# A change to a kernel

A Trainium2 kernel in raw Bass. Each change is traced through the code before it is run; then its result is given, and at the end why.

## The inputs

From the reference program:

~~~python
kernel_name = 'mk_gnn_preln_d1_gnn_r8_e9d974'
_drawn_inputs = setup_inputs
def setup_inputs(seed: int=0):
    np.random.seed(seed)
    _w = jnp.asarray
    def _rec_inputs():
        import jax
        import jax.numpy as jnp
        _gk = jax.random.key(seed)
        x = -0.0002928 + 1 * jax.random.normal(jax.random.fold_in(_gk, 1), (1250, 512), jnp.float32)
        _s = jax.random.randint(jax.random.fold_in(_gk, 2), (20000,), 0, 1250, jnp.int32)
        _d = jax.random.randint(jax.random.fold_in(_gk, 3), (20000,), 0, 1250, jnp.int32)
        _loop = jnp.arange(1250, dtype=jnp.int32)
        src = jnp.concatenate([_s, _d, _loop])
        dst = jnp.concatenate([_d, _s, _loop])
        _o = jnp.argsort(dst, stable=True)
        src = src[_o]
        dst = dst[_o]
        return (x, src, dst)
    x, src, dst = _rec_inputs()
    def _L0_gnn_setup():
        import jax, jax.numpy as jnp
        import numpy as np
        N, IN_DIM, OUT_DIM, H = (1024, 512, 512, 4)
        E = 16384
        HC = H * OUT_DIM
        key = jax.random.key(seed)
        ks = jax.random.split(key, 12)
        s = 1.0 / np.sqrt(IN_DIM)
        return {'x': jax.random.normal(ks[0], (N, IN_DIM), dtype=jnp.float32), 'edge_index': jax.random.randint(ks[1], (2, E), 0, N, dtype=jnp.int64), 'Wq': jax.random.normal(ks[2], (IN_DIM, HC), dtype=jnp.float32) * s, 'bq': jnp.zeros((HC,), dtype=jnp.float32), 'Wk': jax.random.normal(ks[3], (IN_DIM, HC), dtype=jnp.float32) * s, 'bk': jnp.zeros((HC,), dtype=jnp.float32), 'Wv': jax.random.normal(ks[4], (IN_DIM, HC), dtype=jnp.float32) * s, 'bv': jnp.zeros((HC,), dtype=jnp.float32), 'Wskip': jax.random.normal(ks[5], (IN_DIM, HC), dtype=jnp.float32) * s, 'bskip': jnp.zeros((HC,), dtype=jnp.float32), 'Wlin': jax.random.normal(ks[6], (HC, OUT_DIM), dtype=jnp.float32) / np.sqrt(HC), 'blin': jnp.zeros((OUT_DIM,), dtype=jnp.float32), 'gamma': jnp.ones((OUT_DIM,), dtype=jnp.float32), 'beta': jnp.zeros((OUT_DIM,), dtype=jnp.float32)}
    _L0_gnn_all = _L0_gnn_setup()
    _L0_gnn_in = {k: v for k, v in _L0_gnn_all.items() if k in ('Wq', 'bq', 'Wk', 'bk', 'Wv', 'bv', 'Wskip', 'bskip', 'Wlin', 'blin', 'gamma', 'beta')}
    del _L0_gnn_all
    return {'x': x, 'src': src, 'dst': dst, 'L0_gnn_Wq': _L0_gnn_in['Wq'], 'L0_gnn_bq': _L0_gnn_in['bq'], 'L0_gnn_Wk': _L0_gnn_in['Wk'], 'L0_gnn_bk': _L0_gnn_in['bk'], 'L0_gnn_Wv': _L0_gnn_in['Wv'], 'L0_gnn_bv': _L0_gnn_in['bv'], 'L0_gnn_Wskip': _L0_gnn_in['Wskip'], 'L0_gnn_bskip': _L0_gnn_in['bskip'], 'L0_gnn_Wlin': _L0_gnn_in['Wlin'], 'L0_gnn_blin': _L0_gnn_in['blin'], 'L0_gnn_gamma': _L0_gnn_in['gamma'], 'L0_gnn_beta': _L0_gnn_in['beta']}
def setup_inputs(seed=0):
    import zlib
    import numpy as np
    out = dict(_drawn_inputs(seed))
    spreads = {'L0_gnn_bq': (0.0, 0.8),
     'L0_gnn_bk': (0.0, 0.8),
     'L0_gnn_bv': (0.0, 0.1),
     'L0_gnn_bskip': (0.0, 0.1),
     'L0_gnn_blin': (0.0, 0.1),
     'L0_gnn_gamma': (1.0, 0.2),
     'L0_gnn_beta': (0.0, 0.1)}
    factors = {}
    for name, (base, spread) in spreads.items():
        noise = np.random.default_rng([zlib.crc32(name.encode()), seed]).standard_normal(out[name].shape)
        drawn = base * np.exp(spread * noise) if base else spread * noise
        out[name] = jnp.asarray(drawn.astype(out[name].dtype))
    for name, factor in factors.items():
        out[name] = (out[name] * factor).astype(out[name].dtype)
    return out
~~~

## The kernel

This version passes the check below. Parts that the changes do not touch are left out, as marked.

~~~python
from contextlib import ExitStack
import concourse.bass as bass
from concourse import mybir
F32 = mybir.dt.float32
F32R = mybir.dt.float32r
F16 = mybir.dt.float16
I16 = mybir.dt.int16
I32 = mybir.dt.int32
ALU = mybir.AluOpType
ACT = mybir.ActivationFunctionType
AX_X = mybir.AxisListType.X
RMAX = bass.bass_isa.ReduceOp.max
P = 128
N = 1250
D = 512
H = 4
KT = D // P
NT = (N + P - 1) // P
NP = NT * P
LAST = N - (NT - 1) * P
E = 41250
EP = 125
CH = E // EP
J = 10
PARTS = 2
JP = J // PARTS
TB = 3
CB = CH // TB
DIV_SHIFT = 14
DIV = (1 << DIV_SHIFT) // J + 1
assert all((n * DIV) >> DIV_SHIFT == n // J for n in range(CH + J)) and (CH + J) * DIV < 1 << 24
SLOTS = 2
WIN_SLOTS = SLOTS + 2
WIN = 32
NW = NP // WIN
SB = (N + 3) // 4
SBP = SB + SB % 2
SCALE = float(D) ** -0.5
BIG = 1e30
COUNT_SCALE = 4.0
NONE = 2.0 ** -60
NONE_SCALE = 2e28
EPS = 1e-5
CH_N = [(0, 512), (512, 1024), (1024, N)]
X_PARTS = [(0, NT // 2), (NT // 2, NT - 1)]
TG = [(0, 4), (4, 8), (8, NT)]
def rows_of(s):
    return P if s < NT - 1 else LAST
def three(nc, out, l_hi, l_lo, r_hi, r_lo, start, stop):
    nc.tensor.matmul(out, l_hi, r_hi, start=start, stop=False, skip_group_check=True)
    nc.tensor.matmul(out, l_hi, r_lo, start=False, stop=False, skip_group_check=True)
    return nc.tensor.matmul(out, l_lo, r_hi, start=False, stop=stop, skip_group_check=True)
QM, KM, VM, LM, SM = range(5)
NAMES = ("Wq", "Wk", "Wv", "Wl", "Ws")
PAIR = {QM: 0, KM: 1, VM: 2, LM: 3, SM: 2}
WORK = ([("M", 0)], [("M", 1), ("M", 2)], [("M", 3)], [("uw", 0)], [("A", 0)], [("A", 1), ("A", 2)],
        [("A", 3), ("turn", 0)], [("vs", 0)], [("B", 0), ("B", 1)], [("B", 2), ("B", 3)])
RAW = {KM: (1, 3, 0), QM: (1, 3, 1), LM: (1, 3, 2), VM: (0, 2, 0), SM: (0, 2, 1)}
SPLIT = {1: ((VM, 0),), 2: ((LM, 0),), 4: ((KM, 1),), 7: ((SM, 0),), 8: ((QM, 1),)}
FETCH = {0: ((VM, 0), (LM, 0)), 2: ((SM, 0),), 3: ((KM, 1),), 6: ((QM, 1),)}
IN_BANKS = [(kind, m) for work in WORK for kind, m in work if kind != "B"]
WH = NW // H
TILE_WINS = P // WIN
UNROLL = 2
MOST_GROUPS = NW * (CH // J)
def fold_and_count(nc, io, keep, dram, sem):
    with ExitStack() as ctx:
        sb = lambda name, shape, dt: ctx.enter_context(nc.sbuf_tensor(name, shape, dt))
        raw = [sb(f"raw{j}", [P, KT, D], F32) for j in range(2)]
        w_hi = [keep["m_hi"]] + [sb(f"w_hi{m}", [P, KT, D], F32R) for m in range(1, 4)]
        w_lo = [keep["m_lo"]] + [sb(f"w_lo{m}", [P, KT, D], F32R) for m in range(1, 4)]
        o_hi, o_lo = keep["a_hi"], keep["a_lo"]
        xs = sb("xs", [P, NT, D], F32)
        zero = sb("zero_r", [P, D], F32R)
        ones = sb("ones", [P, P], F32)
        zero16 = sb("zero16", [EP, SB], F16)
# ... lines 77 to 105 left out
        with ExitStack() as early:
            tmp = lambda name, dt: early.enter_context(nc.sbuf_tensor(name, [EP, CH], dt))
            src_i, dst_i, dw_i = (tmp(name, I32) for name in ("src_i", "dst_i", "dw_i"))
            srcf, dstf, dwf, blk = (tmp(name, F32) for name in ("srcf", "dstf", "dwf", "blk"))
        hot_key = sb("hot_key", [EP, SLOTS, J, P], F16)
        hot_col = sb("hot_col", [EP, SLOTS, J, SBP], F16)
        flat = xs[:, :, :].rearrange("p t d -> p (t d)")
        logs = [flat[:, s * 4 * SB:(s + 1) * 4 * SB] for s in range(2)]
        uw_rows = flat[0:4, 8 * SB:8 * SB + D]
        vs_rows = flat[0:4, 8 * SB + D:8 * SB + 2 * D]
        prod = [ctx.enter_context(nc.psum_tensor(f"prod{j}", [P, D], F32)) for j in range(2)]
        bps = [ctx.enter_context(nc.psum_tensor(f"bps{m}", [P, D], F32)) for m in range(KT)]
        wbank = [ctx.enter_context(nc.psum_tensor(f"wbank{k}", [P, D], F32)) for k in range(2)]
        win = [b[:, 0:SB] for b in wbank]
        dots = wbank[0][:, 448:448 + H]
        hps = [b[:, :].rearrange("p (c n) -> p c n", c=KT) for b in prod + bps[:2]]
        gps = [bps[b][0:CB, 0:EP] for b in range(TB)]
        edges_in, bias_in, row_in = sem("edges_in"), sem("bias_in"), sem("row_in")
        x_in = [sem(f"x_in{k}") for k in range(len(X_PARTS) + 1)]
# ... lines 125 to 128 left out
                                                         sem("vals_done"), sem("rng_done"))
        vs_turn, vs_cleared, dve_turn = sem("vs_turn"), sem("vs_cleared"), sem("dve_turn")
        stats_done, var_done, std_done, norm_done = sem("stats_done"), sem("var_done"), sem("std_done"), sem("norm_done")
        h_done, ht_done, ht_hi, ht_lo = sem("h_done"), sem("ht_done"), sem("ht_hi_done"), sem("ht_lo_done")
        w_hi_done = [sem(f"w_hi_done{m}") for m in range(5)]
        w_lo_done = [sem(f"w_lo_done{m}") for m in range(5)]
        eye_added = sem("eye_added")
        bias_ready, dots_done = sem("bias_ready"), sem("dots_done")
# ... lines 137 to 145 left out
        logs_done, masked = sem("logs_done"), sem("masked")
# ... lines 147 to 149 left out
        def schedule():
            for hh in range(UNROLL):
                for i in range(WH):
                    yield hh * WH + i, hh, i
        TILES = UNROLL * WH // TILE_WINS
        SLOT_USES = (TILES + 1) // 2, TILES // 2
        MASK_AT = {min(TILE_WINS * (tile + 1) + 1, UNROLL * WH - 1): tile for tile in range(TILES)}
        def slot_uses(rd, tile):
            return SLOT_USES[tile % 2] * rd + tile // 2
        def raw_uses(h, m):
            return RAW[m][1] * h + RAW[m][2]
        def of_head(rd, hh, following):
            h = UNROLL * rd + hh + following
            return h, (h % H if following and hh == UNROLL - 1 else h)
        def quarters(h, kind, m):
            return 8 * h + (0 if kind == "M" else 4) + m
        def in_bank(hh, kind, m):
            n = len(IN_BANKS) * hh + IN_BANKS.index((kind, m))
            return prod[n % 2], n
        PER_ROUND = UNROLL * len(IN_BANKS)
        def done_before(h, kind=None, m=0):
            return len(IN_BANKS) * (h + 1) + (IN_BANKS.index((kind, m)) + 1 if kind else 0)
# ... lines 172 to 215 left out
            def iota(out, pattern, base=0, step=0):
                nc.gpsimd.iota(out, pattern=pattern, base=base, channel_multiplier=step,
                               allow_small_or_imprecise_dtypes=True).then_inc(consts, 1)
# ... lines 219 to 230 left out
            def split_lo(h, m):
                pool.wait_ge(w_hi_done[m], h + 1)
                nc.gpsimd.tensor_tensor(w_lo[PAIR[m]][:, :, :], raw[RAW[m][0]][:, :, :],
                                        w_hi[PAIR[m]][:, :, :].bitcast(F32), ALU.subtract).then_inc(w_lo_done[m], 1)
                pool.wait_ge(w_lo_done[m], h + 1)
                pool.sem_inc(raw_free[RAW[m][0]], 1)
# ... lines 237 to 247 left out
        def _(act):
            def split_hi(h, m):
                act.wait_ge(raw_in[RAW[m][0]], 16 * raw_uses(h, m) + 16)
                if m in (QM, KM):
                    act.wait_ge(prod_done, done_before(h - 1, "uw"))
                elif m == SM:
                    act.wait_ge(prod_done, done_before(h, "A", KT - 1))
                else:
                    act.wait_ge(b_part, h + 1)
                if m == LM:
                    act.wait_ge(eye_added, h + 1)
                nc.scalar.copy(w_hi[PAIR[m]][:, :, :], raw[RAW[m][0]][:, :, :]).then_inc(w_hi_done[m], 1)
            def store(taken, lows, m, to):
                act.wait_ge(prod_hi, taken)
                act.wait_ge(prod_lo, lows)
                act.dma_start(to(0)[:, m, :], o_hi[:, m, :].bitcast(F32)).then_inc(stored[m], 16)
                act.dma_start(to(1)[:, m, :], o_lo[:, m, :].bitcast(F32)).then_inc(stored[m], 16)
            def take_product(rd, hh, kind, m):
                bank, n = in_bank(hh, kind, m)
                act.wait_ge(prod_done, done_before(UNROLL * rd) + n + 1)
                act.wait_ge(stored[m], 32 * (2 * (UNROLL * rd + hh) + (kind == "A")) + 32)
                nc.scalar.copy(o_hi[:, m, :], bank[:, :]).then_inc(prod_hi, 1)
            act.sem_inc(logs_done, 2)
            for m in range(KT):
# ... lines 272 to 274 left out
            nc.scalar.activation(std[:, :], std[:, :], ACT.Sqrt).then_inc(std_done, 1)
            act.wait_ge(norm_done, 1)
            for t in range(NT):
                nc.scalar.activation(xs[:, t, :], xs[:, t, :], ACT.Relu, bias=nmr[:, t:t + 1],
                                     scale=rstd[:, t:t + 1]).then_inc(h_done, 1)
                if t >= 1:
                    act.wait_ge(ht_done, t)
                    nc.scalar.copy(keep["hT_hi"][:, :, (t - 1) * P:t * P], hps[(t - 1) % len(hps)]).then_inc(ht_hi, 1)
            act.wait_ge(ht_done, NT)
            nc.scalar.copy(keep["hT_hi"][:, :, (NT - 1) * P:NP], hps[(NT - 1) % len(hps)]).then_inc(ht_hi, 1)
            split_hi(0, QM)
            act.wait_ge(tiny_done, 1)
            act.wait_ge(bias_ready, 1)
            with act.Fori(0, H // UNROLL) as rd:
                pending = []
                act.wait_ge(prod_done, done_before(UNROLL * rd))
                act.sem_inc(act_turn, 1)
                nc.scalar.copy(bias_now[:, :, :, :], bias_r[:, bass.ds(UNROLL * KT * rd, UNROLL * KT)]).then_inc(now_ready, 1)
                for wi, hh, i in schedule():
                    h = UNROLL * rd + hh
# ... lines 295 to 313 left out
                        if kind in "MA":
                            take_product(rd, hh, kind, m)
            act.wait_ge(b_done, 1)
            for m in range(KT):
                act.wait_ge(stored[m], 16 * 4 * H + 32)
                nc.scalar.copy(o_hi[:, m, :], bps[m][:, :]).then_inc(prod_hi, 1)
            act.wait_ge(rows_done, 1)
            nc.scalar.copy(keep["v_row"][:, :], prod[0][:, :])
        @block.vector
        def _(dve):
# ... lines 324 to 326 left out
            def sums_of_x(tiles):
                for _ in range(tiles):
                    t = rows_left.pop(0)
                    if t in arrivals:
                        dve.wait_ge(x_in[arrivals[t]], 16)
                    nc.vector.bn_stats(stats[:, t, :], xs[:, t, :]).then_inc(stats_done, 1)
            def step(ins, tiles=0):
                count[0] += 1
                ins.then_inc(step_d, 1)
                sums_of_x(tiles)
                dve.wait_ge(step_d, count[0])
            dve.sem_inc(ht_lo, len(hps))
            dve.sem_inc(prod_lo, 2)
            dve.wait_ge(edges_in, 32)
            step(nc.vector.tensor_scalar(dw_i[:, :], dst_i[:, :], 5, None, ALU.arith_shift_right))
# ... lines 342 to 353 left out
                nc.vector.tensor_reduce(ends[:, b, 0:1], gps[b], AX_X, ALU.min)
                last = nc.vector.tensor_reduce(ends[:, b, 1:2], gps[b], AX_X, ALU.max)
            step(last, 1)
            dve.wait_ge(consts, 12)
            for b in range(TB):
                last = nc.vector.tensor_scalar(flag0[:, b, :], win_i[:, :], ends[:, b, 0:1], None, ALU.is_ge)
            step(last, 1)
# ... lines 361 to 395 left out
            step(last)
            nc.vector.tensor_scalar(std[:, :], mv[:, :, 1], EPS, None, ALU.add).then_inc(var_done, 1)
            dve.wait_ge(std_done, 1)
            step(nc.vector.reciprocal(rstd[:, :], std[:, :]))
            nc.vector.scalar_tensor_tensor(out=nmr[:, :], in0=mv[:, :, 0], scalar=-1.0, in1=rstd[:, :],
                                           op0=ALU.mult, op1=ALU.mult).then_inc(norm_done, 1)
            dve.wait_ge(rng_done, 1)
            step(nc.vector.tensor_scalar(first_chunk[:, :], rng[0:1, 0, :], -1.0, float(CH), ALU.mult, ALU.add))
# ... lines 404 to 409 left out
            nc.vector.tensor_tensor(win_range[:, 1, :], to_last[:, :], first_chunk[:, :], ALU.add)
            nc.vector.tensor_copy(win_range[:, 0, :], first_chunk[:, :]).then_inc(ranges_ready, 1)
            dve.wait_ge(dots_done, 1)
            nc.vector.tensor_copy(keep["bqbk"][:, :], dots)
            dve.wait_ge(ranges_ready, 1)
            turns = [dve.alloc_register(f"dve_turn{k}") for k in range(SLOTS)]
            for turn in turns:
                dve.reg_mov(turn, 1)
            def keys_of(w, slot):
                nc.vector.tensor_scalar(win_iota[:, slot, :], iota_key[:, :], win_key[:, bass.ds(w, 1)], None, ALU.add
                                        ).then_inc(win_keys, 1)
            keys_of(0, 0)
            for t in range(NT):
                dve.wait_ge(ht_hi, t + 1)
                nc.vector.tensor_tensor(keep["hT_lo"][:, :, t * P:(t + 1) * P], hps[t % len(hps)],
                                        keep["hT_hi"][:, :, t * P:(t + 1) * P].bitcast(F32),
                                        ALU.subtract).then_inc(ht_lo, 1)
            nc.vector.memset(vs_rows, 0.0).then_inc(vs_cleared, 1)
            with dve.Fori(0, H // UNROLL) as rd:
                pending = []
# ... lines 430 to 436 left out
                            last = nc.vector.scalar_tensor_tensor(out=d, in0=keep["ident"][:, :],
                                                                  scalar=first[:, bass.ds(h, 1)], in1=d,
                                                                  op0=ALU.mult, op1=ALU.add)
# ... lines 440 to 503 left out
        def _(pe):
            def product(out, a, b, m, start, stop):
                a, b = PAIR[a], PAIR[b]
                for c in range(KT):
                    last = three(nc, out, w_hi[a][:, c, m * P:(m + 1) * P], w_lo[a][:, c, m * P:(m + 1) * P],
                                 w_hi[b][:, c, :], w_lo[b][:, c, :], start and c == 0, stop and c == KT - 1)
                return last
            def bias_rows(out, hh, group, matrix, start, stop):
                for c in range(KT):
                    for half, w in enumerate((w_hi, w_lo)):
                        last = nc.tensor.matmul(out[0:4, :], bias_now[:, hh * KT + c, group, :], w[PAIR[matrix]][:, c, :],
                                                start=start and c == 0 and half == 0,
                                                stop=stop and c == KT - 1 and half == 1, skip_group_check=True)
                return last
# ... lines 518 to 554 left out
                last = nc.tensor.transpose(gps[b], dwf[:, b * CB:(b + 1) * CB], keep["ident"][0:EP, 0:EP])
            last.then_inc(gt_done, 1)
            pe.wait_ge(bias_ready, 1)
            nc.tensor.matmul(dots, ones[:, :], bkq4[:, :], start=True, stop=True).then_inc(dots_done, 1)
            for t in range(NT):
                pe.wait_ge(h_done, t + 1)
                pe.wait_ge(ht_lo, t + 1)
                for c in range(KT):
                    last = nc.tensor.transpose(hps[t % len(hps)][:, c, :], xs[:, t, c * P:(c + 1) * P], keep["ident"][:, :])
                last.then_inc(ht_done, 1)
            pe.wait_ge(ht_lo, NT + len(hps))
            pe.wait_ge(ranges_ready, 1)
            for m in range(KT):
                nc.tensor.matmul(bps[m][:, :], zero[:, 0:P], zero[:, :], start=True, stop=False, skip_group_check=True)
# ... lines 569 to 598 left out
            nc.tensor.matmul(prod[0][:, :], pick_v[:, :], vs_rows, start=True, stop=True)
            nc.tensor.matmul(prod[1][:, :], pick_s[:, :], vs_rows, start=True, stop=True).then_inc(rows_done, 1)
def attend(nc, io, keep, dram, sem):
    with ExitStack() as ctx:
        sb = lambda name, shape, dt: ctx.enter_context(nc.sbuf_tensor(name, shape, dt))
        m_r = [keep["m_hi"], keep["m_lo"]]
        a_r = [keep["a_hi"], keep["a_lo"]]
        g_r = [sb(f"g_{x}", [P, NT, D], F32R) for x in ("hi", "lo")]
        qt_r = [sb(f"qt_{x}", [P, KT, P], F32R) for x in ("hi", "lo")]
        pt_r = [sb(f"pt_{x}", [P, NT, P], F32R) for x in ("hi", "lo")]
        q = sb("q", [P, KT, NP], F32)
        y = sb("y", [P, NT, D], F32)
        probs = sb("probs", [P, N], F32)
        logs = sb("logs_in", [P, N], F32)
        w_r = sb("w_r", [P, KT, 2, H], F32R)
        r = sb("r", [P, H * NT], F32)
        r2 = sb("r2", [P, NT, 2 * H], F32)
        r3 = sb("r3", [P, NT, H], F32)
# ... lines 617 to 624 left out
        rstd = sb("rstd2", [P, NT], F32)
        nmr = sb("nmr2", [P, NT], F32)
        x = q[:, :, :].rearrange("p c n -> p (c n)").rearrange("p (t d) -> p t d", t=NT)
        h_r = (keep["hT_hi"], keep["hT_lo"])
        sps = ctx.enter_context(nc.psum_tensor("sps", [P, 3 * 512], F32))
        tps = [ctx.enter_context(nc.psum_tensor(f"tps{g}", [P, 4, P], F32)) for g in range(len(TG))]
        wps = [ctx.enter_context(nc.psum_tensor(f"wps{b}", [P, 512], F32)) for b in range(2)]
# ... lines 632 to 638 left out
        w_r_done, r_done, r_out, r_turned, r_ready = (sem("w_r_done"), sem("r_done"), sem("r_out"), sem("r_turned"),
                                                      sem("r_ready"))
        chain, mx_done, amax_done, total_done, share_done = (sem("chain"), sem("mx_done"), sem("amax_done"),
                                                           sem("total_done"), sem("share_done"))
        m_ready, q_padded = sem("m_ready"), sem("q_padded")
        u_done, row_turn, r2_cleared = sem("u_done"), sem("row_turn"), sem("r2_cleared")
        st_done, yb_done = sem("st_done"), sem("yb_done")
        var_done, std_done, norm_ready = sem("var_done"), sem("std_done2"), sem("norm_ready")
        z_done, zg_done, xb_done, out_early, out_late, out_stored = (
            sem("z_done"), sem("zg_done"), sem("xb_done"), sem("out_early"), sem("out_late"), sem("out_stored"))
        block = ctx.enter_context(nc.Block())
        W0, W1, START = 11 + NT, 11, NT // 2
        R_ROWS, R_TURN = 3, 7
        EARLY = NT - 3
        BATCHES = [(0, EARLY), (EARLY, NT - 1), (NT - 1, NT)]
        def use(h, i):
            return START + (W0, W1)[i % 2] * h + i // 2
        def use_pv(h, t):
            return START + W0 * h + 11 + t
        @block.sync
        def _(sp):
# ... lines 660 to 667 left out
            for start, end in ((0, NT // 2), (NT // 2, NT - 1)):
                sp.dma_start(x[:, start:end, :], io["x"][start * P:end * P, :].rearrange("(t p) d -> p t d", p=P)
                             ).then_inc(x_in, 16)
            sp.dma_start(x[0:LAST, NT - 1, :], io["x"][(NT - 1) * P:N, :]).then_inc(x_in, 16)
            with sp.Fori(0, EARLY) as t:
                sp.wait_ge(out_early, t + 1)
# ... lines 674 to 703 left out
        def _(pe):
            def scores(c, n):
                a, b = CH_N[c]
                for k in range(KT):
                    last = three(nc, sps[:, a:b], qt_r[0][:, k, :], qt_r[1][:, k, :], h_r[0][:, k, a:b],
                                 h_r[1][:, k, a:b], k == 0, k == KT - 1)
                if c == len(CH_N) - 1:
                    last.then_inc(s_done, 1)
            def transposes(g, n):
                pe.wait_ge(pt_lo, 3 * n + g + 1)
                a, b = TG[g]
                for s in range(a, b):
                    last = nc.tensor.transpose(tps[g][0:rows_of(s), s - a, :], probs[:, s * P:s * P + rows_of(s)],
                                               keep["ident"][:, :])
                last.then_inc(t_done, 1)
            def apply(h, t, n):
                pe.wait_ge(w_free[0], use_pv(h, t) + 1)
                pe.wait_ge(g_lo, NT * h + NT)
                for g, (a, b) in enumerate(TG):
                    pe.wait_ge(pt_lo, 3 * n + g + 4)
                    for s in range(a, b):
                        p = rows_of(s)
                        last = three(nc, wps[0][:, :], pt_r[0][0:p, s, :], pt_r[1][0:p, s, :], g_r[0][0:p, s, :],
                                     g_r[1][0:p, s, :], s == 0, s == NT - 1)
                last.then_inc(w_done[0], 1)
            def rows_times(s, i, before):
                b = i % 2
                pe.wait_ge(w_free[b], before + 1)
                for k in range(KT):
                    last = three(nc, wps[b][:, :], h_r[0][:, k, s * P:(s + 1) * P], h_r[1][:, k, s * P:(s + 1) * P],
                                 a_r[0][:, k, :], a_r[1][:, k, :], k == 0, k == KT - 1)
                last.then_inc(w_done[b], 1)
            pe.sem_inc(s_done, 1)
            pe.sem_inc(m_ready, 1)
            for s in range(NT):
                if s == R_ROWS:
                    pe.wait_ge(w_r_done, 1)
                    for a, b in CH_N:
                        for k in range(KT):
                            for half in range(2):
                                last = nc.tensor.matmul(sps[0:2 * H, a:b], w_r[:, k, :, :].rearrange("p a h -> p (a h)"),
                                                        h_r[half][:, k, a:b], start=(k == 0 and half == 0),
                                                        stop=(k == KT - 1 and half == 1))
                    last.then_inc(r_done, 1)
                if s == R_TURN:
                    pe.wait_ge(r_out, 1)
                    for t in range(NT):
                        last = nc.tensor.transpose(tps[0][0:rows_of(t), 0, t * 2 * H:(t + 1) * 2 * H],
                                                   probs[0:2 * H, t * P:t * P + rows_of(t)], keep["ident"][0:2 * H, 0:2 * H])
                    last.then_inc(r_turned, 1)
                rows_times(s, s, s // 2)
            pe.wait_ge(w_done[1], START)
            pe.sem_inc(a_used, 1)
            pe.wait_ge(r_ready, 1)
            with pe.Fori(0, H) as h:
                pe.wait_ge(m_ready, h + 1)
                for m in range(KT):
# ... lines 761 to 770 left out
                pe.wait_ge(a_in, 32 * h + 32)
                for s in range(NT // 2):
                    rows_times(s, 12 + s, use(h, 12 + s))
                pe.wait_ge(qt_lo, NT * h + 1)
                for c in range(len(CH_N)):
                    scores(c, NT * h)
                for s in range(NT // 2, NT):
# ... lines 778 to 795 left out
        def _(act):
            def q_hi(h, t, n):
                act.wait_ge(s_done, n + 1)
                nc.scalar.copy(qt_r[0][:, :, :], q[:, :, bass.ds(t * P, P)]).then_inc(qt_hi, 1)
            def softmax(n):
                act.wait_ge(shift_done, n + 1)
                nc.scalar.activation(probs[:, :], sps[:, 0:N], ACT.Exp, bias=shift[:, :],
                                     accum_out=den[:, :]).then_inc(exp_done, 1)
            def take_g(h, s):
                i = 12 + s
                act.wait_ge(w_done[i % 2], use(h, i) + 1)
                nc.scalar.copy(g_r[0][:, s, :], wps[i % 2][:, :]).then_inc(g_hi, 1)
            def take_pt(n):
                for g, (a, b) in enumerate(TG):
                    act.wait_ge(t_done, 3 * n + g + 1)
                    whole = [s for s in range(a, b) if rows_of(s) == P]
                    z = a + len(whole)
                    last = nc.scalar.copy(pt_r[0][:, a:z, :], tps[g][:, 0:z - a, :])
                    if z < b:
                        last = nc.scalar.copy(pt_r[0][0:LAST, z, :], tps[g][0:LAST, z - a, :])
                    last.then_inc(pt_hi, 1)
            act.sem_inc(w_free[0], 1)
            act.sem_inc(w_free[1], 1)
            act.wait_ge(q_padded, 1)
            def start_head(h):
                nc.scalar.mul(u[:, :], keep["uw"][:, 0:KT, bass.ds(h, 1)].rearrange("p c a -> p (c a)"), SCALE
                              ).then_inc(u_done, 1)
                act.wait_ge(u_done, h + 1)
                for m in range(KT):
                    for c, (a, b) in enumerate(CH_N):
                        i = 3 * m + c
                        act.wait_ge(w_done[i % 2], use(h, i) + 1)
                        nc.scalar.activation(q[:, m, a:b], wps[i % 2][:, 0:b - a], ACT.Identity,
                                             bias=u[:, m:m + 1], scale=SCALE).then_inc(w_free[i % 2], 1)
                act.wait_ge(w_free[0], use(h, 10) + 2)
                act.wait_ge(w_free[1], use(h, 11) + 2)
                q_hi(h, 0, NT * h)
                for s in range(NT // 2):
                    take_g(h, s)
                q_hi(h, 1, NT * h + 1)
                take_g(h, NT // 2)
                softmax(NT * h)
                for s in range(NT // 2 + 1, NT):
                    take_g(h, s)
            def step(h, t):
                n = NT * h + t
                take_pt(n)
                q_hi(h, t + 2, n + 2)
                softmax(n + 1)
            def batch_std(b):
                start, end = BATCHES[b]
                act.wait_ge(var_done, b + 1)
                nc.scalar.activation(std[:, start:end], std[:, start:end], ACT.Sqrt).then_inc(std_done, 1)
                act.wait_ge(norm_ready, b + 1)
            def z(start, end):
                for t in range(start, end):
                    nc.scalar.activation(y[:, t, :], y[:, t, :], ACT.Identity, bias=nmr[:, t:t + 1],
                                         scale=rstd[:, t:t + 1]).then_inc(z_done, 1)
# ... lines 854 to 876 left out
        def _(dve):
            def q_lo(t, n):
                dve.wait_ge(qt_hi, n + 1)
                nc.vector.tensor_tensor(qt_r[1][:, :, :], q[:, :, bass.ds(t * P, P)], qt_r[0][:, :, :].bitcast(F32),
                                        ALU.subtract).then_inc(qt_lo, 1)
# ... lines 882 to 894 left out
            def split_g(h, s):
                i = 12 + s
                dve.wait_ge(g_hi, NT * h + s + 1)
                nc.vector.tensor_tensor(g_r[1][:, s, :], wps[i % 2][:, :], g_r[0][:, s, :].bitcast(F32),
                                        ALU.subtract).then_inc(w_free[i % 2], 1)
                if s == NT - 1:
                    dve.wait_ge(w_free[1], use(h, 21) + 2)
                    dve.sem_inc(g_lo, NT)
            def split_pt(n):
                for g, (a, b) in enumerate(TG):
                    dve.wait_ge(pt_hi, 3 * n + g + 1)
                    z = a + len([s for s in range(a, b) if rows_of(s) == P])
                    last = nc.vector.tensor_tensor(pt_r[1][:, a:z, :], tps[g][:, 0:z - a, :],
                                                   pt_r[0][:, a:z, :].bitcast(F32), ALU.subtract)
                    if z < b:
                        last = nc.vector.tensor_tensor(pt_r[1][0:LAST, z, :], tps[g][0:LAST, z - a, :],
                                                       pt_r[0][0:LAST, z, :].bitcast(F32), ALU.subtract)
                    last.then_inc(pt_lo, 1)
            def take_share(t, n):
                dve.wait_ge(exp_done, n + 1)
                nc.vector.tensor_scalar(has[:, bass.ds(t, 1)], den[:, :], 0.0, None, ALU.is_gt)
                nc.vector.tensor_scalar(total[:, :], den[:, :], 2.0 ** -60, None, ALU.max).then_inc(total_done, 1)
                dve.wait_ge(total_done, n + 1)
                nc.vector.reciprocal(share[:, :], total[:, :]).then_inc(share_done, 1)
            def add_head(h, t, n):
                dve.wait_ge(share_done, n + 2)
                dve.wait_ge(w_done[0], use_pv(h, t) + 1)
                yt = y[:, bass.ds(t, 1), :].rearrange("p a d -> p (a d)")
                nc.vector.scalar_tensor_tensor(out=yt, in0=wps[0][:, :], scalar=share[:, :], in1=yt, op0=ALU.mult,
                                               op1=ALU.add).then_inc(w_free[0], 1)
            count = [0]
            def step(ins):
                count[0] += 1
                ins.then_inc(chain, 1)
                dve.wait_ge(chain, count[0])
# ... lines 930 to 933 left out
            step(nc.vector.tensor_copy(w_r[:, :, 0, :], w))
            nc.vector.tensor_tensor(w_r[:, :, 1, :], w, w_r[:, :, 0, :].bitcast(F32), ALU.subtract).then_inc(w_r_done, 1)
            nc.vector.memset(r2[:, :, :], 0.0).then_inc(r2_cleared, 1)
            for s in range(NT):
                if s == R_ROWS:
                    dve.wait_ge(r_done, 1)
                    nc.vector.tensor_copy(probs[0:2 * H, :], sps[0:2 * H, 0:N]).then_inc(r_out, 1)
                if s == R_TURN:
                    dve.wait_ge(r_turned, 1)
                    dve.wait_ge(r2_cleared, 1)
                    turned = tps[0][:, 0, 0:2 * H * NT].rearrange("p (t a) -> p t a", t=NT)
                    nc.vector.tensor_copy(r2[:, 0:NT - 1, :], turned[:, 0:NT - 1, :])
                    step(nc.vector.tensor_copy(r2[0:LAST, NT - 1, :], turned[0:LAST, NT - 1, :]))
                    step(nc.vector.tensor_tensor(r3[:, :, :], r2[:, :, 0:H], r2[:, :, H:2 * H], ALU.add))
                    for h in range(H):
                        last = nc.vector.tensor_scalar(r[:, h * NT:(h + 1) * NT], r3[:, :, h], keep["bqbk"][:, h:h + 1],
                                                       SCALE, ALU.add, ALU.mult)
                    last.then_inc(r_ready, 1)
                dve.wait_ge(w_done[s % 2], s // 2 + 1)
                nc.vector.tensor_tensor(y[:, s, :], wps[s % 2][:, :], keep["s_row"][:, :], ALU.add
                                        ).then_inc(w_free[s % 2], 1)
            dve.wait_ge(r_ready, 1)
            def start_head(h):
                q_lo(0, NT * h)
                for s in range(NT // 2):
                    split_g(h, s)
                row_max(NT * h)
                q_lo(1, NT * h + 1)
                for s in range(NT // 2, NT):
                    split_g(h, s)
            def tile_stats(t):
                dve.wait_ge(w_free[0], use_pv(H - 1, t) + 2)
                yt = y[:, bass.ds(t, 1), :].rearrange("p a d -> p (a d)")
                nc.vector.scalar_tensor_tensor(out=yt, in0=keep["v_row"][:, :], scalar=has[:, bass.ds(t, 1)], in1=yt,
                                               op0=ALU.mult, op1=ALU.add).then_inc(yb_done, 1)
                dve.wait_ge(yb_done, t + 1)
                nc.vector.bn_stats(stats[:, bass.ds(t, 1), :].rearrange("p a b -> p (a b)"), yt).then_inc(st_done, 1)
            def batch_var(b):
                start, end = BATCHES[b]
                dve.wait_ge(st_done, end)
                for t in range(start, end):
                    last = nc.vector.bn_aggr(mv[:, t, :], stats[:, t, :])
                step(last)
                nc.vector.tensor_scalar(std[:, start:end], mv[:, start:end, 1], EPS, None, ALU.add).then_inc(var_done, 1)
            def batch_norm(b):
                start, end = BATCHES[b]
                dve.wait_ge(std_done, b + 1)
                step(nc.vector.reciprocal(rstd[:, start:end], std[:, start:end]))
                nc.vector.scalar_tensor_tensor(out=nmr[:, start:end], in0=mv[:, start:end, 0], scalar=-1.0,
                                               in1=rstd[:, start:end], op0=ALU.mult, op1=ALU.mult).then_inc(norm_ready, 1)
            def times_gamma(t):
                p = rows_of(t)
                dve.wait_ge(z_done, t + 1)
                nc.vector.tensor_tensor(y[0:p, t, :], y[0:p, t, :], gamma[0:p, :], ALU.mult).then_inc(zg_done, 1)
            def finish(t):
                times_gamma(t)
                dve.wait_ge(zg_done, t + 1)
                dve.wait_ge(xb_done, t + 1)
                p = rows_of(t)
                nc.vector.tensor_tensor(y[0:p, t, :], y[0:p, t, :], x[0:p, t, :], ALU.add).then_inc(out_late, 1)
# ... lines 994 to 1050 left out
def build(nc, io):
    with ExitStack() as ctx:
        keep_sb = lambda name, shape, dt: ctx.enter_context(nc.sbuf_tensor(name, shape, dt))
        sem = lambda name: ctx.enter_context(nc.semaphore(name))
        keep = {
            "hT_hi": keep_sb("hT_hi", [P, KT, NP], F32R),
            "hT_lo": keep_sb("hT_lo", [P, KT, NP], F32R),
            "m_hi": keep_sb("m_hi", [P, KT, D], F32R),
            "m_lo": keep_sb("m_lo", [P, KT, D], F32R),
            "a_hi": keep_sb("a_hi", [P, KT, D], F32R),
            "a_lo": keep_sb("a_lo", [P, KT, D], F32R),
            "ident": keep_sb("ident", [P, P], F32),
            "uw": keep_sb("uw", [P, 2 * KT, H], F32),
            "bqbk": keep_sb("bqbk", [P, H], F32),
# ... lines 1065 to 1067 left out
        r32 = lambda name, shape: nc.dram_tensor(name, shape, F32).ap()
        dram = {
            "M": r32("M_parts", [H, 2, P, KT, D]),
            "A": r32("A_parts", [H, 2, P, KT, D]),
            "L": nc.dram_tensor("log_counts", [NT, P, N], F32).ap(),
        }
        with ExitStack() as sems:
            fold_and_count(nc, io, keep, dram, lambda name: sems.enter_context(nc.semaphore(name)))
        attend(nc, io, keep, dram, sem)
def kernel(x, src, dst, L0_gnn_Wq, L0_gnn_bq, L0_gnn_Wk, L0_gnn_bk, L0_gnn_Wv, L0_gnn_bv, L0_gnn_Wskip, L0_gnn_bskip,
# ... lines 1078 to 1093 left out
    io = {name: nc.dram_tensor(f"in_{name}", a.shape, mybir.dt.from_np(a.dtype), kind="ExternalInput").ap()
          for name, a in arrays.items()}
    io["out"] = nc.dram_tensor("out", (N, D), F32, kind="ExternalOutput").ap()
# ... lines 1097 to 1100 left out
~~~

## The check

Each version is built for the chip and then run in the instruction-level simulator with its race detector on. The run must end, and the outputs must be finite and agree with the reference within bounds. A version can fail by a data race, a semaphore race, a deadlock, NaN or inf, wrong values, a read of memory that it has not written, or a refusal by the build. The simulator fills memory that was never written with NaN and refuses most reads of bytes that still belong to an earlier tile. The race detector takes semaphore waits and drains, with what follows from them, as order. Queue order serves between TensorE's matmuls and transposes, except in the row-tile case below; on another engine it does not order a compute instruction's write after an earlier compute instruction's read, whatever the distance. It also counts as data races, when nothing orders them, two engines on one PSUM bank and 32-partition quadrant, reads included; two matmuls from different row tiles of one tiling mode into one bank and quadrant; and two Pool instructions in which different Q7 cores both read or both write the same 16 partitions, the cores being counted from each operand's start partition. A wait on an engine's compute instruction covers its earlier compute instructions. Most reads of SBUF or PSUM bytes last written under another tensor's name are refused, padding included.

## Change 1, to the kernel above

~~~diff
--- before.py
+++ after.py
@@ -70,7 +70,7 @@
         w_hi = [keep["m_hi"]] + [sb(f"w_hi{m}", [P, KT, D], F32R) for m in range(1, 4)]
         w_lo = [keep["m_lo"]] + [sb(f"w_lo{m}", [P, KT, D], F32R) for m in range(1, 4)]
         o_hi, o_lo = keep["a_hi"], keep["a_lo"]
-        xs = sb("xs", [P, NT, D], F32)
+        xs = keep["h"]
         zero = sb("zero_r", [P, D], F32R)
         ones = sb("ones", [P, P], F32)
         zero16 = sb("zero16", [EP, SB], F16)
@@ -109,7 +109,7 @@
             srcf, dstf, dwf, blk = (tmp(name, F32) for name in ("srcf", "dstf", "dwf", "blk"))
         hot_key = sb("hot_key", [EP, SLOTS, J, P], F16)
         hot_col = sb("hot_col", [EP, SLOTS, J, SBP], F16)
-        flat = xs[:, :, :].rearrange("p t d -> p (t d)")
+        flat = sb("logs_and_rows", [P, 8 * SB + 2 * D], F32)
         logs = [flat[:, s * 4 * SB:(s + 1) * 4 * SB] for s in range(2)]
         uw_rows = flat[0:4, 8 * SB:8 * SB + D]
         vs_rows = flat[0:4, 8 * SB + D:8 * SB + 2 * D]
@@ -118,7 +118,6 @@
         wbank = [ctx.enter_context(nc.psum_tensor(f"wbank{k}", [P, D], F32)) for k in range(2)]
         win = [b[:, 0:SB] for b in wbank]
         dots = wbank[0][:, 448:448 + H]
-        hps = [b[:, :].rearrange("p (c n) -> p c n", c=KT) for b in prod + bps[:2]]
         gps = [bps[b][0:CB, 0:EP] for b in range(TB)]
         edges_in, bias_in, row_in = sem("edges_in"), sem("bias_in"), sem("row_in")
         x_in = [sem(f"x_in{k}") for k in range(len(X_PARTS) + 1)]
@@ -129,7 +128,7 @@
                                                          sem("vals_done"), sem("rng_done"))
         vs_turn, vs_cleared, dve_turn = sem("vs_turn"), sem("vs_cleared"), sem("dve_turn")
         stats_done, var_done, std_done, norm_done = sem("stats_done"), sem("var_done"), sem("std_done"), sem("norm_done")
-        h_done, ht_done, ht_hi, ht_lo = sem("h_done"), sem("ht_done"), sem("ht_hi_done"), sem("ht_lo_done")
+        h_done, gt_read = sem("h_done"), sem("gt_read")
         w_hi_done = [sem(f"w_hi_done{m}") for m in range(5)]
         w_lo_done = [sem(f"w_lo_done{m}") for m in range(5)]
         eye_added = sem("eye_added")
@@ -275,14 +274,10 @@
             nc.scalar.activation(std[:, :], std[:, :], ACT.Sqrt).then_inc(std_done, 1)
             act.wait_ge(norm_done, 1)
             for t in range(NT):
+                if t == NT // 2:
+                    split_hi(0, QM)
                 nc.scalar.activation(xs[:, t, :], xs[:, t, :], ACT.Relu, bias=nmr[:, t:t + 1],
                                      scale=rstd[:, t:t + 1]).then_inc(h_done, 1)
-                if t >= 1:
-                    act.wait_ge(ht_done, t)
-                    nc.scalar.copy(keep["hT_hi"][:, :, (t - 1) * P:t * P], hps[(t - 1) % len(hps)]).then_inc(ht_hi, 1)
-            act.wait_ge(ht_done, NT)
-            nc.scalar.copy(keep["hT_hi"][:, :, (NT - 1) * P:NP], hps[(NT - 1) % len(hps)]).then_inc(ht_hi, 1)
-            split_hi(0, QM)
             act.wait_ge(tiny_done, 1)
             act.wait_ge(bias_ready, 1)
             with act.Fori(0, H // UNROLL) as rd:
@@ -314,6 +309,7 @@
                         if kind in "MA":
                             take_product(rd, hh, kind, m)
             act.wait_ge(b_done, 1)
+            act.wait_ge(h_done, NT)
             for m in range(KT):
                 act.wait_ge(stored[m], 16 * 4 * H + 32)
                 nc.scalar.copy(o_hi[:, m, :], bps[m][:, :]).then_inc(prod_hi, 1)
@@ -335,7 +331,6 @@
                 ins.then_inc(step_d, 1)
                 sums_of_x(tiles)
                 dve.wait_ge(step_d, count[0])
-            dve.sem_inc(ht_lo, len(hps))
             dve.sem_inc(prod_lo, 2)
             dve.wait_ge(edges_in, 32)
             step(nc.vector.tensor_scalar(dw_i[:, :], dst_i[:, :], 5, None, ALU.arith_shift_right))
@@ -354,6 +349,7 @@
                 nc.vector.tensor_reduce(ends[:, b, 0:1], gps[b], AX_X, ALU.min)
                 last = nc.vector.tensor_reduce(ends[:, b, 1:2], gps[b], AX_X, ALU.max)
             step(last, 1)
+            dve.sem_inc(gt_read, 1)
             dve.wait_ge(consts, 12)
             for b in range(TB):
                 last = nc.vector.tensor_scalar(flag0[:, b, :], win_i[:, :], ends[:, b, 0:1], None, ALU.is_ge)
@@ -419,11 +415,6 @@
                 nc.vector.tensor_scalar(win_iota[:, slot, :], iota_key[:, :], win_key[:, bass.ds(w, 1)], None, ALU.add
                                         ).then_inc(win_keys, 1)
             keys_of(0, 0)
-            for t in range(NT):
-                dve.wait_ge(ht_hi, t + 1)
-                nc.vector.tensor_tensor(keep["hT_lo"][:, :, t * P:(t + 1) * P], hps[t % len(hps)],
-                                        keep["hT_hi"][:, :, t * P:(t + 1) * P].bitcast(F32),
-                                        ALU.subtract).then_inc(ht_lo, 1)
             nc.vector.memset(vs_rows, 0.0).then_inc(vs_cleared, 1)
             with dve.Fori(0, H // UNROLL) as rd:
                 pending = []
@@ -556,13 +547,7 @@
             last.then_inc(gt_done, 1)
             pe.wait_ge(bias_ready, 1)
             nc.tensor.matmul(dots, ones[:, :], bkq4[:, :], start=True, stop=True).then_inc(dots_done, 1)
-            for t in range(NT):
-                pe.wait_ge(h_done, t + 1)
-                pe.wait_ge(ht_lo, t + 1)
-                for c in range(KT):
-                    last = nc.tensor.transpose(hps[t % len(hps)][:, c, :], xs[:, t, c * P:(c + 1) * P], keep["ident"][:, :])
-                last.then_inc(ht_done, 1)
-            pe.wait_ge(ht_lo, NT + len(hps))
+            pe.wait_ge(gt_read, 1)
             pe.wait_ge(ranges_ready, 1)
             for m in range(KT):
                 nc.tensor.matmul(bps[m][:, :], zero[:, 0:P], zero[:, :], start=True, stop=False, skip_group_check=True)
@@ -607,7 +592,7 @@
         qt_r = [sb(f"qt_{x}", [P, KT, P], F32R) for x in ("hi", "lo")]
         pt_r = [sb(f"pt_{x}", [P, NT, P], F32R) for x in ("hi", "lo")]
         q = sb("q", [P, KT, NP], F32)
-        y = sb("y", [P, NT, D], F32)
+        y = keep["h"]
         probs = sb("probs", [P, N], F32)
         logs = sb("logs_in", [P, N], F32)
         w_r = sb("w_r", [P, KT, 2, H], F32R)
@@ -625,7 +610,7 @@
         rstd = sb("rstd2", [P, NT], F32)
         nmr = sb("nmr2", [P, NT], F32)
         x = q[:, :, :].rearrange("p c n -> p (c n)").rearrange("p (t d) -> p t d", t=NT)
-        h_r = (keep["hT_hi"], keep["hT_lo"])
+        h_r = [sb(f"hT_{x}", [P, KT, NP], F32R) for x in ("hi", "lo")]
         sps = ctx.enter_context(nc.psum_tensor("sps", [P, 3 * 512], F32))
         tps = [ctx.enter_context(nc.psum_tensor(f"tps{g}", [P, 4, P], F32)) for g in range(len(TG))]
         wps = [ctx.enter_context(nc.psum_tensor(f"wps{b}", [P, 512], F32)) for b in range(2)]
@@ -641,6 +626,7 @@
         chain, mx_done, amax_done, total_done, share_done = (sem("chain"), sem("mx_done"), sem("amax_done"),
                                                            sem("total_done"), sem("share_done"))
         m_ready, q_padded = sem("m_ready"), sem("q_padded")
+        ht_done, ht_hi, ht_lo = sem("ht_done"), sem("ht_hi_done"), sem("ht_lo_done")
         u_done, row_turn, r2_cleared = sem("u_done"), sem("row_turn"), sem("r2_cleared")
         st_done, yb_done = sem("st_done"), sem("yb_done")
         var_done, std_done, norm_ready = sem("var_done"), sem("std_done2"), sem("norm_ready")
@@ -648,7 +634,7 @@
             sem("z_done"), sem("zg_done"), sem("xb_done"), sem("out_early"), sem("out_late"), sem("out_stored"))
         block = ctx.enter_context(nc.Block())
         W0, W1, START = 11 + NT, 11, NT // 2
-        R_ROWS, R_TURN = 3, 7
+        hps = tps[1:]
         EARLY = NT - 3
         BATCHES = [(0, EARLY), (EARLY, NT - 1), (NT - 1, NT)]
         def use(h, i):
@@ -735,8 +721,17 @@
                 last.then_inc(w_done[b], 1)
             pe.sem_inc(s_done, 1)
             pe.sem_inc(m_ready, 1)
+            def turn_h(t):
+                pe.wait_ge(ht_lo, t + 1)
+                for c in range(KT):
+                    last = nc.tensor.transpose(hps[t % 2][:, c, :], y[:, t, c * P:(c + 1) * P], keep["ident"][:, :])
+                last.then_inc(ht_done, 1)
+            pe.sem_inc(ht_lo, 2)
+            turn_h(0)
+            turn_h(1)
             for s in range(NT):
-                if s == R_ROWS:
+                if s == NT - 1:
+                    pe.wait_ge(ht_lo, NT + 2)
                     pe.wait_ge(w_r_done, 1)
                     for a, b in CH_N:
                         for k in range(KT):
@@ -745,16 +740,17 @@
                                                         h_r[half][:, k, a:b], start=(k == 0 and half == 0),
                                                         stop=(k == KT - 1 and half == 1))
                     last.then_inc(r_done, 1)
-                if s == R_TURN:
-                    pe.wait_ge(r_out, 1)
-                    for t in range(NT):
-                        last = nc.tensor.transpose(tps[0][0:rows_of(t), 0, t * 2 * H:(t + 1) * 2 * H],
-                                                   probs[0:2 * H, t * P:t * P + rows_of(t)], keep["ident"][0:2 * H, 0:2 * H])
-                    last.then_inc(r_turned, 1)
+                pe.wait_ge(ht_lo, s + 3)
                 rows_times(s, s, s // 2)
+                if s + 2 < NT:
+                    turn_h(s + 2)
+            pe.wait_ge(r_out, 1)
+            for t in range(NT):
+                last = nc.tensor.transpose(tps[0][0:rows_of(t), 0, t * 2 * H:(t + 1) * 2 * H],
+                                           probs[0:2 * H, t * P:t * P + rows_of(t)], keep["ident"][0:2 * H, 0:2 * H])
+            last.then_inc(r_turned, 1)
             pe.wait_ge(w_done[1], START)
             pe.sem_inc(a_used, 1)
-            pe.wait_ge(r_ready, 1)
             with pe.Fori(0, H) as h:
                 pe.wait_ge(m_ready, h + 1)
                 for m in range(KT):
@@ -771,6 +767,7 @@
                 pe.wait_ge(a_in, 32 * h + 32)
                 for s in range(NT // 2):
                     rows_times(s, 12 + s, use(h, 12 + s))
+                pe.wait_ge(r_ready, 1)
                 pe.wait_ge(qt_lo, NT * h + 1)
                 for c in range(len(CH_N)):
                     scores(c, NT * h)
@@ -816,6 +813,9 @@
                     last.then_inc(pt_hi, 1)
             act.sem_inc(w_free[0], 1)
             act.sem_inc(w_free[1], 1)
+            for t in range(NT):
+                act.wait_ge(ht_done, t + 1)
+                nc.scalar.copy(h_r[0][:, :, t * P:(t + 1) * P], hps[t % 2][:, :, :]).then_inc(ht_hi, 1)
             act.wait_ge(q_padded, 1)
             def start_head(h):
                 nc.scalar.mul(u[:, :], keep["uw"][:, 0:KT, bass.ds(h, 1)].rearrange("p c a -> p (c a)"), SCALE
@@ -934,24 +934,31 @@
             step(nc.vector.tensor_copy(w_r[:, :, 0, :], w))
             nc.vector.tensor_tensor(w_r[:, :, 1, :], w, w_r[:, :, 0, :].bitcast(F32), ALU.subtract).then_inc(w_r_done, 1)
             nc.vector.memset(r2[:, :, :], 0.0).then_inc(r2_cleared, 1)
+            def h_lo(t):
+                dve.wait_ge(ht_hi, t + 1)
+                nc.vector.tensor_tensor(h_r[1][:, :, t * P:(t + 1) * P], hps[t % 2][:, :, :],
+                                        h_r[0][:, :, t * P:(t + 1) * P].bitcast(F32), ALU.subtract).then_inc(ht_lo, 1)
+            h_lo(0)
+            h_lo(1)
             for s in range(NT):
-                if s == R_ROWS:
+                if s == NT - 1:
                     dve.wait_ge(r_done, 1)
                     nc.vector.tensor_copy(probs[0:2 * H, :], sps[0:2 * H, 0:N]).then_inc(r_out, 1)
-                if s == R_TURN:
-                    dve.wait_ge(r_turned, 1)
-                    dve.wait_ge(r2_cleared, 1)
-                    turned = tps[0][:, 0, 0:2 * H * NT].rearrange("p (t a) -> p t a", t=NT)
-                    nc.vector.tensor_copy(r2[:, 0:NT - 1, :], turned[:, 0:NT - 1, :])
-                    step(nc.vector.tensor_copy(r2[0:LAST, NT - 1, :], turned[0:LAST, NT - 1, :]))
-                    step(nc.vector.tensor_tensor(r3[:, :, :], r2[:, :, 0:H], r2[:, :, H:2 * H], ALU.add))
-                    for h in range(H):
-                        last = nc.vector.tensor_scalar(r[:, h * NT:(h + 1) * NT], r3[:, :, h], keep["bqbk"][:, h:h + 1],
-                                                       SCALE, ALU.add, ALU.mult)
-                    last.then_inc(r_ready, 1)
                 dve.wait_ge(w_done[s % 2], s // 2 + 1)
                 nc.vector.tensor_tensor(y[:, s, :], wps[s % 2][:, :], keep["s_row"][:, :], ALU.add
                                         ).then_inc(w_free[s % 2], 1)
+                if s + 2 < NT:
+                    h_lo(s + 2)
+            dve.wait_ge(r_turned, 1)
+            dve.wait_ge(r2_cleared, 1)
+            turned = tps[0][:, 0, 0:2 * H * NT].rearrange("p (t a) -> p t a", t=NT)
+            nc.vector.tensor_copy(r2[:, 0:NT - 1, :], turned[:, 0:NT - 1, :])
+            step(nc.vector.tensor_copy(r2[0:LAST, NT - 1, :], turned[0:LAST, NT - 1, :]))
+            step(nc.vector.tensor_tensor(r3[:, :, :], r2[:, :, 0:H], r2[:, :, H:2 * H], ALU.add))
+            for h in range(H):
+                last = nc.vector.tensor_scalar(r[:, h * NT:(h + 1) * NT], r3[:, :, h], keep["bqbk"][:, h:h + 1],
+                                               SCALE, ALU.add, ALU.mult)
+            last.then_inc(r_ready, 1)
             dve.wait_ge(r_ready, 1)
             def start_head(h):
                 q_lo(0, NT * h)
@@ -1053,8 +1060,7 @@
         keep_sb = lambda name, shape, dt: ctx.enter_context(nc.sbuf_tensor(name, shape, dt))
         sem = lambda name: ctx.enter_context(nc.semaphore(name))
         keep = {
-            "hT_hi": keep_sb("hT_hi", [P, KT, NP], F32R),
-            "hT_lo": keep_sb("hT_lo", [P, KT, NP], F32R),
+            "h": keep_sb("h", [P, NT, D], F32),
             "m_hi": keep_sb("m_hi", [P, KT, D], F32R),
             "m_lo": keep_sb("m_lo", [P, KT, D], F32R),
             "a_hi": keep_sb("a_hi", [P, KT, D], F32R),
~~~

### Trace

1. The hunks, in order.
- `xs = keep["h"]`: the node tile becomes a kept [128, 10, 512] F32 tensor.
- `flat` becomes its own tensor `logs_and_rows`, carrying `logs`, `uw_rows` and `vs_rows`.
- `hps` leaves the fold, with `ht_done`, `ht_hi`, `ht_lo`. `gt_read` is added.
- ACT: `split_hi(0, QM)` moves to t == 5 of the Relu loop, the hT_hi copies go, and a final `h_done` wait is added.
- DVE: the credit on `ht_lo` and the hT_lo loop go. `gt_read` is raised after the `ends` reductions.
- PE in the fold: the transposes and the wait `ht_lo >= NT + len(hps)` go. A wait on `gt_read` replaces them.
- Attend: `y = keep["h"]`, `h_r` becomes local, `hps = tps[1:]`, and transposes interleave with the skip rows. The `r` rows move to s == 9 and the turn goes after the loop.
- PE's `r_ready` wait moves to before `scores`.
- `keep` loses hT_hi and hT_lo and gains h.

2. Space. hT_hi and hT_lo took 4*1280*4 = 20480 bytes each per partition, and xs took 20480. In the fold these 61440 bytes become h at 20480 plus flat at (2504+1024)*4 = 14112. In attend, 40960 + 20480 stays 20480 + 40960. There is no growth.

3. Are bytes of `flat` read before being written? They used to be covered by writes under xs. `vs_rows` has a printed memset. The writers of `logs` and `uw_rows` are left out. Their views keep the same extents, and `logs` spans 4*313 = 1252 columns, matching four blocks of `win`. Nothing printed reads a byte ahead of its writer, though the log store is not visible.

4. Does moving `split_hi(0, QM)` stall? It waits for `raw_in[1] >= 32` and for `prod_done`, whose credit is in a left-out line. If PE gives that credit after its new waits, it needs `gt_read` and `ranges_ready`. Both come from DVE work that depends on `norm_done`, `rng_done` and earlier steps, not on `h_done`. `norm_done` needs `std_done`, which ACT has already issued. No printed cycle runs through h tiles 5 to 9.

5. PSUM in the fold. `gps` are views of bps[0..2]; DVE reduces them, `step(last, 1)` waits on `step_d`, and only then comes `dve.sem_inc(gt_read, 1)`. PE waits for it before `nc.tensor.matmul(bps[m][:, :], zero...)`. So the increment stands behind completion and the bps banks are ordered.

6. What else did the removed `ht_lo` wait order? DVE issues `nc.vector.tensor_copy(keep["bqbk"][:, :], dots)` without an increment, after the instruction that raises `ranges_ready`. `dots` is columns 448 to 451 of wbank[0], the bank of `win[0]`. Formerly PE waited for DVE subtractions later than that copy. Now `gt_read` and `ranges_ready` both precede it, so neither orders PE's first write of wbank[0] against this read. Does something else? `keys_of(0, 0)` follows the copy on DVE and raises `win_keys`. A wait on that instruction covers the copy, and the one-hot operands of window 0 depend on `win_iota`. A matmul that waits for those operands is therefore ordered. An opening matmul with `zero16`, issued ahead of that wait, would not be. The PE window lines and any turn handshake are left out, so this stays a real possibility without a printed conflicting write.

7. `hot_key` and `hot_col` reuse the bytes of the early edge tensors. `keys_of(0, 0)` was already ahead of the removed DVE loop, and DVE waits for `rng_done` before it; PE's `dwf` transposes are behind `gt_done`, with the reductions after them. No printed line ties this reuse to the removed hT chain.

8. The attend transposes, first trips. PE gives `ht_lo` 2, and `turn_h(0)` and `turn_h(1)` pass at 1 and 2, writing tps[1] and tps[2]. ACT copies at `ht_done >= 1`, then DVE subtracts at `ht_hi >= 1`, giving `ht_lo` 3. `rows_times(0)` waits for 3, so both halves of tile 0 exist. `turn_h(2)` waits for 3 and rewrites tps[1] after DVE, and hence ACT, has read it. PE's credit precedes the first `ht_done`, so DVE's increments cannot overtake it.

9. Middle and last trips. At s = 4 PE needs `ht_lo >= 7`, which is the credit plus h_lo(0..4), and DVE issued h_lo(4) at s = 2. At s = 7 PE turns tile 9. DVE, after adding row 7, runs h_lo(9), giving 12. At s = 9 PE needs `NT + 2` = 12. It then reads columns of all 10 tiles of `h_r` for the `w_r` product, fully written: 10 tiles of 128 columns cover 1280.

10. Does y overwrite h too early? DVE writes y[:, s, :] after h_lo(s), which followed `ht_done >= s + 1` through ACT. PE's last read of h tile s is that transpose. Tile 9 is turned at PE's s = 7, before `w_done[1]` reaches 5.

11. Is there a cycle at s = 9? PE raises `r_done` without waiting for DVE's row 9. DVE copies sps to probs and raises `r_out`. PE runs `rows_times(9)` after `w_free[1] >= 5`, that is 1 plus rows 1, 3, 5, 7, then waits for `r_out`, and turns into tps[0], which `hps` excludes. DVE adds row 9 and waits for `r_turned`. The 80 columns fit in 128.

12. The later `r_ready` wait. PE's projection work in between writes wps, guarded by `w_free`. `scores` overwrites sps only after `r_ready`, which is later on DVE than its sps read. The tps[0] read is also earlier than `r_ready`. probs is rewritten by ACT only after `shift_done`, and DVE's `start_head` follows its own `r_ready` wait. The first head use needs `w_free[0] >= 6`: 1 plus rows 0, 2, 4, 6, 8 gives exactly 6.

13. Padding and operands. xs[:, 9, :] is read on all 128 partitions by bn_stats as before, so its filling is in left-out lines and lands in the same tensor. The fp32 transposes go to PSUM, ACT and DVE read PSUM and write SBUF, and each DVE subtract takes one PSUM input: all legal by the Trainium skill's PSUM page. The added `act.wait_ge(h_done, NT)` settles h before the block ends.

14. Weighing. The attend pipeline counts out exactly. The riskiest new access there is the reuse of tps[1] and tps[2], closed by `pe.wait_ge(ht_lo, t + 1)`. The one open matter is the DVE read of `dots` in wbank[0], which lost its direct cover. The `win_keys` chain probably orders it, but an early opening matmul would make it a PSUM data race. On the printed lines a pass is the likelier outcome, with that race as the main alternative.

Verdict before the run: it passes the check (chance of passing: 58 in 100).

### Result

The version failed with a data race.

~~~text
PsumBankConflict: PSUM bank conflict (core 0): PE WRITE(wbank0) and the earlier DVE READ(wbank0) both use PSUM bank 6, partitions 0-31, and nothing orders them: the earlier instruction is DVE instruction #83 and engine PE is only synchronized with DVE instructions through #82.
Prior Instruction I-1040 : DVE TensorCopy wait:S[dots_done]>=1 out=[dt.float32@bqbk_set:[[4, 128], [1, 4]]] in=[dt.float32@wbank0_set+448:[[512, 128], [1, 4]]] 
Current Instruction I-2686 :  PE Matmult wait:S[logs_done]>=R[PE_tmp_2683] out=[dt.float32@wbank0_set:[[512, 128], [1, 313]]] in=[dt.float16@zero16_set:[[313, 125], [1, 313]], dt.float16@zero16_set:[[313, 125], [1, 128]]] start_tensor_calc=True stop_tensor_calc=False tile_size=(128, 128) tile_position=(0, 0) 
~~~

## Trying a fix

Step 6 found this fault. The message's DVE #83 is the uncounted `dots` copy; #82 likely raises `ranges_ready`. PE's conflicting write is the `zero16` opener of `wbank0`, waiting on `logs_done`. PE must wait for that copy's completion, which a second `gt_read` count supplies.

~~~diff
--- before.py
+++ after.py
@@ -407,5 +407,5 @@
             nc.vector.tensor_copy(win_range[:, 0, :], first_chunk[:, :]).then_inc(ranges_ready, 1)
             dve.wait_ge(dots_done, 1)
-            nc.vector.tensor_copy(keep["bqbk"][:, :], dots)
+            nc.vector.tensor_copy(keep["bqbk"][:, :], dots).then_inc(gt_read, 1)
             dve.wait_ge(ranges_ready, 1)
             turns = [dve.alloc_register(f"dve_turn{k}") for k in range(SLOTS)]
@@ -548,5 +548,5 @@
             pe.wait_ge(bias_ready, 1)
             nc.tensor.matmul(dots, ones[:, :], bkq4[:, :], start=True, stop=True).then_inc(dots_done, 1)
-            pe.wait_ge(gt_read, 1)
+            pe.wait_ge(gt_read, 2)
             pe.wait_ge(ranges_ready, 1)
             for m in range(KT):
~~~

The count is 2: one from `dve.sem_inc(gt_read, 1)` and one from the copy, so both the `ends` reductions and the read of `dots` precede the window matmuls. PE issues the `dots` matmul before this wait, and the removed `ht_lo` wait already stood behind the same copy, so no new cycle arises. No space is added. The remaining risk is a later ordering lost in left-out lines, since the run stopped inside the fold; the printed attend counts hold. Chance of passing: 83 in 100.

The patched version passed the check.

The pass, which was not repeated on a chip, confirms that the missing order was the one to the `dots` copy and shows that the check finds no second fault behind it. The patch cures the fault and keeps the change whole. PE's `zero` matmuls into `bps`, which do not touch `wbank0`, also stand behind the copy, as they did before the change. Calling #82 the one that likely raises `ranges_ready` remains an inference.

## Why change 1 failed

By the check's rule, two engines on one PSUM bank and quadrant need an order between them even when their columns differ. Before the change, `pe.wait_ge(ht_lo, NT + len(hps))` counted DVE subtractions issued after the copy, and so covered it. By the Trainium skill's PSUM page, a real overlap raises `PSUM_COLLISION` and can return wrong data; whether the two would overlap on a chip was not run.

The trace in hindsight. Step 6 found the place, left it as "a real possibility", and step 14 then assumed "The `win_keys` chain probably orders it". Nothing printed made the first `wbank[0]` matmul depend on the window keys. The printed code leaned the other way: `zero16` is [EP, SB], a shape fit to open a [P, SB] window, zeros need no `win_iota`, and the bps banks are opened with `zero` in the same manner. After the deletion, the printed DVE credits that PE waits for ahead of the loop both precede the copy, so the burden lay on finding an ordering edge.

Step 4 misplaces `gt_read`: `dve.sem_inc(gt_read, 1)` stands before DVE's `norm_done` instruction and its wait for `rng_done`, so it depends on neither, though the step's finding of no printed cycle agrees with the patched version's run. Step 14 called it the loss of "direct cover" yet forecast a pass.

To carry over. When a removed block takes a wait with it, list the earlier instructions of the engine waited for that conflict with what the waiting engine does next, whether or not they carry an increment, and find a remaining order that covers each. For two engines on PSUM compare banks and quadrants, not columns.
